# A change to a kernel

A Trainium2 kernel in Tile for eight cores. Each change is traced through the code before it is run; then its result is given, and at the end why.

## The inputs

From the reference program:

~~~python
kernel_name = 'mk_perceiver_d1_seqx_r2_7343de'
~~~

The reference program's inputs, by name, type and shape, before any split over the cores:

~~~text
x: bfloat16 [16, 64, 512]
ctx_1024: bfloat16 [16, 1601, 512]
L0_xattn_Wq: bfloat16 [512, 512]
L0_xattn_bq: bfloat16 [512]
L0_xattn_Wkv: bfloat16 [512, 1024]
L0_xattn_bkv: bfloat16 [1024]
L0_xattn_Wout: bfloat16 [512, 512]
L0_xattn_bout: bfloat16 [512]
L0_attn_Wq: bfloat16 [512, 512]
L0_attn_Wk: bfloat16 [512, 512]
L0_attn_Wv: bfloat16 [512, 512]
L0_attn_Wo: bfloat16 [512, 512]
L0_ffn_w1: bfloat16 [8, 2048, 512]
L0_ffn_w2: bfloat16 [8, 512, 1024]
L0_ffn_router_w: bfloat16 [8, 512]
~~~

## The kernel

This version passes the check below. Parts that the changes do not touch are left out, as marked.

~~~python
import ml_dtypes
import numpy as np
import concourse.bass as bass
from concourse import mybir
BF = mybir.dt.bfloat16
F32 = mybir.dt.float32
AF = mybir.ActivationFunctionType
ALU = mybir.AluOpType
AX = mybir.AxisListType
GROUPS = [list(range(8))]
SCALE = 32 ** -0.5
LC = 1601
NJ = 13
CAP = 256
L_MIN, L_MAX = 1e-18, 1e30
I16 = mybir.dt.int16
I32 = mybir.dt.int32
def input_shard_spec():
    a = ("core_a", "core_b", "hbm")
    return {
        "x": (a, None, None),
        "ctx_1024": (a, None, None),
        "L0_ffn_w1": (a, None, None),
        "L0_ffn_w2": (a, None, None),
    }
class K:
    pass
def constants():
    p = np.arange(128)
    cols = {}
    cols["ident"] = np.eye(128)
    cols["id64"] = (p[:, None] % 64 == np.arange(64)[None, :]) * 1.0
    cols["hm"] = (p[:, None] // 32 == np.arange(4)[None, :]) * 1.0
    cols["tri"] = (p[:, None] < np.arange(128)[None, :] % 64) * 1.0
    tok = np.zeros((128, 8, 2))
    tok[:64, :, 0] = p[:64, None] + 1
    tok[:64, :, 1] = 64 * np.arange(8)[None, :]
    cols["tok"] = tok.reshape(128, 16)
    cols["selm"] = (p[:, None] % 16 == 4 * np.arange(4)[None, :] + p[:, None] // 32) * 1.0
    cols["ones"] = np.ones((128, 128))
    cols["low"] = np.ones((128, 128)) * (p[:, None] < 64)
    cols["swap"] = (p[:, None] == (np.arange(128)[None, :] + 64) % 128) * 1.0
    where, off = {}, 0
    for n, v in cols.items():
        where[n] = (off, off + v.shape[1])
        off += v.shape[1]
    return np.concatenate(list(cols.values()), axis=1).astype(ml_dtypes.bfloat16), where
def setup(tc, ins, k):
    nc = tc.nc
    w = k.w
    pid = nc.sync.partition_id()
    k.wkv = [w.tile([128, 4, 128, 2], BF, name=f"wkv{g}") for g in range(4)]
    wkvs = ins["L0_xattn_Wkv"].rearrange("(k p) c -> p k c", p=128)
    k.ctxT = []
    for b in range(2):
        row = []
        for c in range(4):
            n = 512 if c < 3 else 80
            if b == 0 and c == 0:
                row.append([k.cx.tile([128, 4, 256], BF, name=f"ctxT0_0{i}") for i in range(2)])
            else:
                row.append(k.cx.tile([128, 4, n], BF, name=f"ctxT{b}_{c}"))
        k.ctxT.append(row)
    def load_ctx(b, c):
        t0, n = (c * 512, 512) if c < 3 else (LC - 80, 80)
        nc.sync.dma_start_transpose(out=k.ctxT[b][c][:], in_=ins["ctx_1024"][b, t0 : t0 + n, :])
    def load_wkv(g):
        nc.sync.dma_start(
            out=k.wkv[g][:].rearrange("p k c two -> p k (c two)"), in_=wkvs[:, :, g * 256 : (g + 1) * 256]
        )
    k.bkvrow = w.tile([1, 512, 2], BF, name="bkvrow")
    nc.scalar.dma_start(out=k.bkvrow[:], in_=ins["L0_xattn_bkv"].rearrange("(o c two) -> o c two", o=1, two=2))
    load_wkv(0)
    for i in range(2):
        nc.sync.dma_start_transpose(out=k.ctxT[0][0][i][:], in_=ins["ctx_1024"][0, i * 256 : (i + 1) * 256, :])
    for g in range(1, 4):
        load_wkv(g)
    k.xbt = w.tile([128, 512], BF, name="xbt")
    nc.sync.dma_start(out=k.xbt[:], in_=ins["x"].rearrange("b t c -> (b t) c"))
    table, where = constants()
    cst_d = nc.inline_tensor(table, name="cst_table")
    cst = w.tile([128, table.shape[1]], BF, name="cst")
    nc.sync.dma_start(out=cst[:], in_=cst_d[:, :])
    def const(n):
        return cst[:, where[n][0] : where[n][1]]
    k.ident, k.id64, k.hm = const("ident"), const("id64"), const("hm")
    k.tri, k.ones, k.selm, k.low = const("tri"), const("ones"), const("selm"), const("low")
    k.tok = const("tok").rearrange("p (c two) -> p c two", two=2)
    k.bq = w.tile([1, 512], BF, name="bq")
    nc.sync.dma_start(out=k.bq[:], in_=ins["L0_xattn_bq"].rearrange("(o c) -> o c", o=1))
    k.wq = w.tile([128, 4, 512], BF, name="wq")
    nc.sync.dma_start(out=k.wq[:], in_=ins["L0_xattn_Wq"].rearrange("(k p) c -> p k c", p=128))
    for c in range(1, 4):
        load_ctx(0, c)
    k.x16 = w.tile([64, 2, 512], BF, name="x16")
    nc.sync.dma_start(out=k.x16[:], in_=ins["x"].rearrange("b t c -> t b c"))
    k.rw = w.tile([8, 512], BF, name="rw")
    nc.sync.dma_start(out=k.rw[:], in_=ins["L0_ffn_router_w"][:, :])
    k.bout = w.tile([1, 512], BF, name="bout")
    nc.sync.dma_start(out=k.bout[:], in_=ins["L0_xattn_bout"].rearrange("(o c) -> o c", o=1))
    k.wo = w.tile([128, 4, 512], BF, name="wout")
    nc.sync.dma_start(out=k.wo[:], in_=ins["L0_xattn_Wout"].rearrange("(k p) c -> p k c", p=128))
    eye_d = nc.inline_tensor(np.eye(8).astype(ml_dtypes.bfloat16), name="eye_table")
    k.mine8 = w.tile([128, 8], BF, name="mine8")
    nc.sync.dma_start(out=k.mine8[:], in_=eye_d[bass.ds(pid, 1), :].to_broadcast([128, 8]))
    for c in range(2):
        load_ctx(1, c)
    k.lin = {}
    for nm in ("Wk", "Wv", "Wq", "Wo"):
        t = w.tile([128, 4, 512], BF, name="lin" + nm)
        nc.sync.dma_start_transpose(out=t[:], in_=ins["L0_attn_" + nm][:, :])
        k.lin[nm] = t
    for c in range(2, 4):
        load_ctx(1, c)
    k.w1T = w.tile([128, 4, 2048], BF, name="w1T")
    for i in range(4):
        nc.sync.dma_start_transpose(
            out=k.w1T[:, :, i * 512 : (i + 1) * 512], in_=ins["L0_ffn_w1"][0, i * 512 : (i + 1) * 512, :]
        )
    k.w2T = w.tile([128, 8, 512], BF, name="w2T")
    nc.sync.dma_start_transpose(out=k.w2T[:], in_=ins["L0_ffn_w2"][0])
    k.swap = w.tile([128, 128], F32, name="swap")
    k.wv = w.tile([128, 4, 512], BF, name="wv")
    for g in range(4):
        eng = nc.gpsimd if g < 2 else nc.vector
        eng.tensor_copy(k.wv[:, :, g * 128 : (g + 1) * 128], k.wkv[g][:, :, :, 1])
    nc.gpsimd.tensor_copy(k.swap[:], const("swap"))
    k.nhalf = w.tile([128, 1], F32, name="nhalf")
    nc.gpsimd.memset(k.nhalf[:], -0.5)
    k.one = w.tile([1, 128], BF, name="one")
    nc.vector.memset(k.one[:], 1.0)
    k.scrap = w.tile([1, 1], F32, name="scrap")
    nc.scalar.activation(k.scrap[:], k.one[:, 0:1], AF.Exp)
    for b in range(2):
        nc.gpsimd.memset(k.vbig[b][:, :, 32], 1.0)
    k.slot = w.tile([128, CAP], I16, name="slot")
    nc.gpsimd.iota(k.slot[:], pattern=[[1, CAP]], base=4096, channel_multiplier=0)
    k.iota = w.tile([128, 513], I16, name="iota")
    nc.gpsimd.iota(k.iota[:], pattern=[[1, 513]], base=0, channel_multiplier=0)
def rstd(tc, k, mv, tag):
    nc = tc.nc
    ve = k.t.tile([128, 2], F32, name="ve_" + tag, tag="ve")
    nc.vector.tensor_scalar(ve[:, 0:1], mv[:, 1:2], 1e-5, None, op0=ALU.add)
    nc.gpsimd.tensor_tensor(ve[:, 1:2], ve[:, 0:1], k.nhalf[:], op=ALU.pow)
    return ve[:, 1:2]
def layernorm(tc, k, src, dst, tag, wait, rest=None):
    nc = tc.nc
    st = k.t.tile([128, 2, nc.vector.BN_STATS_DIM], F32, name="st_" + tag, tag="st")
    nc.vector.bn_stats(st[:, 0, :], src)
    yield wait
    sp = k.psM.tile([128, nc.vector.BN_STATS_DIM], F32, name="stp", tag="c")
    nc.tensor.matmul(sp[:], lhsT=k.swap[:], rhs=st[:, 0, :], start=True, stop=True)
    nc.vector.tensor_copy(st[:, 1, :], sp[:])
    mv = k.t.tile([128, nc.vector.BN_AGGR_DIM], F32, name="mv_" + tag, tag="mv")
    nc.vector.bn_aggr(mv[:], st[:])
    rs = rstd(tc, k, mv, tag)
    done = nc.vector.tensor_scalar(dst, src, mv[:, 0:1], rs, op0=ALU.subtract, op1=ALU.mult)
    if rest is not None:
        full = k.t.tile([128, 256], F32, name="full", tag="full")
        off = k.t.tile([128, 1], F32, name="off", tag="off")
        nc.vector.scalar_tensor_tensor(off[:], mv[:, 0:1], -1.0, rs, op0=ALU.mult, op1=ALU.mult)
        nc.scalar.activation(full[:], src, AF.Identity, bias=off[:, 0:1], scale=rs)
        nc.vector.tensor_tensor(rest, full[:], dst, op=ALU.subtract)
    return done
def transpose2(tc, k, src, name):
    nc = tc.nc
    tp = k.psM.tile([128, 2, 128], BF, name="tp", tag="c")
    for j in range(2):
        nc.tensor.transpose(tp[:, j, :], src[:, j * 128 : (j + 1) * 128], k.ident)
    out = k.t.tile([128, 2, 128], BF, name=name, tag="xT")
    nc.vector.tensor_copy(out[:], tp[:])
    return out
def kt_cols(xT, kt):
    return xT[:, kt % 2, 64 * (kt // 2) : 64 * (kt // 2) + 64]
def queries(tc, k):
    nc = tc.nc
    bp = k.psM.tile([128, 4], F32, name="bqp", tag="c")
    for g in range(4):
# ... lines 179 to 185 left out
    k.bqc = k.w.tile([128, 4], F32, name="bqc")
    nc.vector.tensor_copy(k.bqc[:], bp[:])
    yield
    st = k.w.tile([128, nc.vector.BN_STATS_DIM], F32, name="st_q")
    nc.vector.bn_stats(st[:], k.xbt[:])
    mv = k.t.tile([128, nc.vector.BN_AGGR_DIM], F32, name="mv_q", tag="mv")
    nc.vector.bn_aggr(mv[:], st[:])
    rs = rstd(tc, k, mv, "q")
    xn = k.t.tile([128, 512], BF, name="xn1", tag="xn")
    nc.vector.tensor_scalar(xn[:], k.xbt[:], mv[:, 0:1], rs, op0=ALU.subtract, op1=ALU.mult)
    tp = k.psM.tile([128, 4, 128], BF, name="tpq", tag="c")
    for i in range(4):
        nc.tensor.transpose(tp[:, i, :], xn[:, i * 128 : (i + 1) * 128], k.ident)
    k.xnT = k.w.tile([128, 4, 128], BF, name="xn1T")
    nc.vector.tensor_copy(k.xnT[:], tp[:])
    yield
    k.QT = k.w.tile([128, 4, 2, 64], BF, name="QT")
    qp = k.psM.tile([128, 4, 128], F32, name="qp", tag="c")
# ... lines 204 to 212 left out
    nc.vector.tensor_tensor(
        k.QT[:].rearrange("p g b t -> p g (b t)"),
        qp[:],
        k.bqc[:].unsqueeze(2).to_broadcast([128, 4, 128]),
        op=ALU.add,
    )
def key_bias(tc, k):
    nc = tc.nc
    p = k.psM.tile([128, 4], F32, name="bkp", tag="c")
# ... lines 222 to 229 left out
    k.bk32 = k.w.tile([128, 4], F32, name="bk32")
    nc.vector.tensor_copy(k.bk32[:], p[:])
def value_bias(tc, k):
    nc = tc.nc
    p = k.psM.tile([128, 512], F32, name="bvp", tag="c")
    nc.tensor.matmul(p[:], lhsT=k.one[:], rhs=k.bkvrow[:, :, 1], start=True, stop=True)
    k.bv = k.w.tile([128, 512], BF, name="bv")
    nc.scalar.activation(k.bv[:], p[:], AF.Copy)
def residual(tc, k, b, dst, stop):
    nc = tc.nc
    for i, (l, r) in enumerate(((k.ident[0:64, 0:64], k.x16[:, b, :]), (k.ones[0:1, 0:64], k.bout[:]))):
        for hh in range(2):
            nc.tensor.matmul(
                dst[64 * hh : 64 * hh + 64, :],
                lhsT=l,
                rhs=r[:, hh * 256 : (hh + 1) * 256],
                start=(i == 0),
                stop=(stop and i == 1),
                skip_group_check=True,
            )
def attention(tc, k, b, mid=lambda: None):
    nc = tc.nc
    KT, V = k.KT[b], k.V[b]
    spent = [0]
    def cost(ns):
        ns, spent[0] = ns + spent[0], 0
        return ns
    def kproj(c, gs):
        src = k.ctxT[b][c]
        for g in gs:
            p = k.psM.tile([128, 512], F32, name="kp", tag="kv")
            parts = [(p[:], src)] if type(src) is not list else [(p[:, i * 256 : (i + 1) * 256], src[i]) for i in range(2)]
            for dst, part in parts:
                for kt in range(4):
                    nc.tensor.matmul(
                        dst, lhsT=k.wkv[g][:, kt, :, 0], rhs=part[:, kt, :], start=(kt == 0), stop=(kt == 3)
                    )
                    if kt == (1 if len(parts) == 1 else 3) and part is parts[0][1]:
                        yield cost(525)
            nc.scalar.activation(
# ... lines 270 to 272 left out
    def kproj_tail():
        p = k.psM.tile([128, 4, 65], F32, name="kp", tag="kv")
# ... lines 275 to 283 left out
        nc.vector.tensor_tensor(
            KT[:, :, 1536:LC], p[:], k.bk32[:].unsqueeze(2).to_broadcast([128, 4, 65]), op=ALU.add
        )
    def vproj(jt):
        c = jt // 4
        s0, n = ((jt % 4) * 128, 128) if jt < 12 else (15, 65)
        src = k.ctxT[b][c]
        if type(src) is list:
            src, s0 = src[jt // 2], s0 % 256
        p = k.psM.tile([128, 512], F32, name="vp", tag="kv")
        for kt in range(4):
# ... lines 295 to 297 left out
            if kt == 1:
                yield cost(525)
        nc.vector.tensor_tensor(V[0:n, jt, :], p[0:n, :], k.bv[0:n, :], op=ALU.add)
    def scores(u):
        jts = [2 * u, 2 * u + 1] if u < 6 else [12]
        n = 128 if u < 6 else 65
        m = len(jts)
        S = k.psA.tile([128, 4, 2, 4, 64], F32, name="S", tag="S")
# ... lines 306 to 315 left out
        P = k.pp.tile([128, 4, 2, 4, 64], BF, name="P", tag="P")
        for a in range(m) if b == 1 else (slice(0, m),):
            nc.scalar.activation(P[0:n, :, a], S[0:n, :, a], AF.Exp, scale=SCALE)
        return P, jts, n
# ... lines 320 to 328 left out
    OL = None
    Ps, sums = [], []
    for u, (jts, c, gs) in enumerate(plan):
# ... lines 332 to 342 left out
        if u == 2:
            OL = k.psA.tile([128, 2, 4, 64], F32, name=f"O{b}", tag="O")
# ... lines 345 to 361 left out
        elif b == 0:
            a = k.pp.tile([128, 4, 4, 64], BF, name="A", tag="A", bufs=4)
            nc.vector.tensor_tensor(a[:], P[:, :, 0], P[:, :, 1], op=ALU.add)
            sums.append(a[:])
            if u % 2 == 1:
                a = k.pp.tile([128, 4, 4, 64], BF, name="A", tag="A", bufs=4)
                nc.vector.tensor_tensor(a[:], sums[-2], sums[-1], op=ALU.add)
                sums[-2:] = [a[:]]
    def last():
        P, ts, n = Ps.pop()
        for a in sums:
            denominators(k, OL, 128, a)
        denominators(k, OL, n, P[0:n, :, 0])
        pv(k, OL, V, ts[0], n, P[0:n, :, 0])
        return normalise(tc, k, OL)
    return last
def pv(k, OL, V, jt, n, P):
    for g in range(4):
        for r in range(4):
            h = 4 * g + r
            k.nc.tensor.matmul(
                OL[32 * r : 32 * r + 32, 0, g, :],
                lhsT=V[0:n, jt, 32 * h : 32 * h + 32],
                rhs=P[:, r, g, :],
                start=(jt == 0 and g == 0),
                stop=(jt == 12 and g == 3),
                skip_group_check=True,
            )
def denominators(k, OL, n, P):
    for r in range(4):
        k.nc.tensor.matmul(
            OL[32 * r : 32 * r + 32, 1].rearrange("p g q -> p (g q)"),
            lhsT=k.ones[0:n, 0:32],
            rhs=P[:, r].rearrange("p g q -> p (g q)"),
            start=False,
            stop=False,
            skip_group_check=True,
        )
def normalise(tc, k, OL):
    nc = tc.nc
    ri = k.t.tile([128, 4, 64], F32, name="ri", tag="ri")
    O = k.t.tile([128, 4, 64], F32, name="Os", tag="full")
    OT = k.t.tile([128, 2, 4, 64], BF, name="OT", tag="OT")
    for h in range(2):
        g = slice(2 * h, 2 * h + 2)
        nc.vector.reciprocal(ri[:, g], OL[:, 1, g])
        nc.vector.tensor_tensor(OT[:, 0, g], OL[:, 0, g], ri[:, g], op=ALU.mult)
    nc.vector.tensor_tensor(O[:], OL[:, 0], ri[:], op=ALU.mult)
    nc.vector.tensor_tensor(OT[:, 1], O[:], OT[:, 0], op=ALU.subtract)
    return OT, ri
def softmax_flag(tc, k, ri, dst):
    nc = tc.nc
    sums = k.t.tile([128, 2], F32, name="lsum", tag="lsum")
    scrap = k.t.tile([128, 4, 64], BF, name="lscrap", tag="lscrap")
    minus = k.t.tile([128, 1], F32, name="lminus", tag="lminus")
    nc.vector.memset(minus[:], -1.0)
    nc.scalar.activation(scrap[:], ri[:], AF.Identity, bias=minus[:, 0:1], accum_out=sums[:, 0:1])
    nc.scalar.activation(scrap[:], ri[:], AF.Sign, scale=L_MAX, bias=minus[:, 0:1], accum_out=sums[:, 1:2])
    ok = k.t.tile([128, 2], F32, name="lok", tag="lok")
    nc.vector.tensor_scalar(ok[:, 0:1], sums[:, 0:1], 1 / L_MIN, None, op0=ALU.is_lt)
    nc.vector.scalar_tensor_tensor(ok[:, 1:2], sums[:, 1:2], 255.5, ok[:, 0:1], op0=ALU.is_gt, op1=ALU.mult)
    nc.vector.tensor_scalar(dst, ok[:, 1:2], -1.0, 1.0, op0=ALU.mult, op1=ALU.add)
def featuremap(tc, k, src, dst, shape, tag, alone):
    nc = tc.nc
    mn = k.t.tile(shape, F32, name="fm_mn" + tag, tag="fm_mn" + tag)
    if alone:
        nc.scalar.activation(mn[:], src, AF.Relu, scale=-1.0)
    else:
        nc.vector.tensor_scalar(mn[:], src, 0.0, -1.0, op0=ALU.min, op1=ALU.mult)
    ex = k.t.tile(shape, F32, name="fm_ex" + tag, tag="fm_ex" + tag)
    nc.scalar.activation(ex[:], mn[:], AF.Exp, scale=-1.0)
    nc.vector.scalar_tensor_tensor(dst, src, 0.0, ex[:], op0=ALU.max, op1=ALU.add)
def run(steps):
    while True:
        try:
            next(steps)
        except StopIteration as done:
            return done.value
class Fill:
    def __init__(self, steps):
        self.steps, self.debt, self.result, self.done = steps, 0, None, False
    def take(self, ns):
        self.debt += ns
        while self.debt > 0 and not self.done:
            try:
                self.debt -= next(self.steps)
            except StopIteration as end:
                self.result, self.done = end.value, True
    def finish(self):
        self.take(1e9)
        return self.result
def weave(steps, fill, least=-1e9):
    while True:
        try:
            ns = next(steps)
            fill.debt = max(fill.debt, least)
            fill.take(ns)
        except StopIteration as done:
            return done.value
def chain(tc, k, b, OT, ri, X=None):
    nc = tc.nc
    ps = k.psM
    alone = X is not None
    t2 = "kv" if alone else "c"
    def stage(bank, lhs, rhs, first, n=4):
        for i in range(n):
            for hh in range(2):
                nc.tensor.matmul(
                    bank[64 * hh : 64 * hh + 64, :],
                    lhsT=lhs(i),
                    rhs=rhs[:, i % 4, hh * 256 : (hh + 1) * 256],
                    start=(first and i == 0),
                    stop=(i == n - 1),
                    skip_group_check=True,
                )
    if alone:
        residual(tc, k, b, X, False)
    yield 1500 if alone else 2400
    if alone:
        x1 = X
        stage(X, lambda i: OT[:, i // 4, i % 4, :], k.wo, False, 8)
    else:
        xp = ps.tile([128, 256], F32, name="xp", tag="c")
        residual(tc, k, b, xp, False)
        stage(xp, lambda i: OT[:, i // 4, i % 4, :], k.wo, False, 8)
        x1 = k.t.tile([128, 256], F32, name="x1", tag="x1")
        nc.vector.tensor_copy(x1[:], xp[:])
    xn = k.t.tile([128, 256], BF, name="xn2", tag="xn")
    yield from layernorm(tc, k, x1[:], xn[:], f"a{b}", 600 if alone else 1600)
    yield 1700 if alone else 2000
    xT = transpose2(tc, k, xn, "xn2T")
    yield 450
    kp = ps.tile([128, 256], F32, name="lkp", tag=t2)
    stage(kp, lambda i: kt_cols(xT, i), k.lin["Wk"], True)
    kf = k.t.tile([128, 256], BF, name="kf", tag="kf")
    featuremap(tc, k, kp[:], kf[:], [128, 256], "k", alone)
    if not alone:
        yield 1300
    vp = ps.tile([128, 256], F32, name="lvp", tag=t2)
    stage(vp, lambda i: kt_cols(xT, i), k.lin["Wv"], True)
    vb = k.vbig[b]
    nc.scalar.activation(vb[:, :, 0:32], vp[:].rearrange("p (h d) -> p h d", d=32), AF.Copy)
    if not alone:
        yield 800
    qp = ps.tile([128, 4, 64], F32, name="lqp", tag="c")
    for g in range(4):
        for kt in range(4):
            nc.tensor.matmul(
                qp[:, g, :],
                lhsT=k.lin["Wq"][:, kt, g * 128 : (g + 1) * 128],
                rhs=kt_cols(xT, kt),
                start=(kt == 0),
                stop=(kt == 3),
            )
    qf = k.t.tile([128, 4, 64], BF, name="qf", tag="qf")
    featuremap(tc, k, qp[:], qf[:], [128, 4, 64], "q", alone)
    yield 400 if alone else 1500
    kvbd = k.t.tile([128, 4, 4, 33], BF, name="kvbd", tag="kvbd")
    hm = k.hm.unsqueeze(1).unsqueeze(3).to_broadcast([128, 2, 4, 33])
    for hh in range(2):
        h0 = 64 * hh
        if not alone and hh == 1:
            yield 500
        kvp = ps.tile([128, 2, 4, 33], F32, name="kvp", tag=t2)
        for j in range(2):
            nc.tensor.matmul(
                kvp[:, j].rearrange("p h d -> p (h d)"),
                lhsT=kf[h0 : h0 + 64, j * 128 : (j + 1) * 128],
                rhs=vb[h0 : h0 + 64, 4 * j : 4 * j + 4, :].rearrange("p h d -> p (h d)"),
                start=True,
                stop=True,
            )
        nc.vector.tensor_tensor(kvbd[:, 2 * hh : 2 * hh + 2], kvp[:], hm, op=ALU.mult)
    yield 900
    npm = ps.tile([128, 2, 4, 33], F32, name="npm", tag=t2)
    for j in range(2):
        for hh in range(2):
            nc.tensor.matmul(
                npm[64 * hh : 64 * hh + 64, j].rearrange("p h d -> p (h d)"),
                lhsT=qf[:, 2 * hh + j, :],
                rhs=kvbd[:, 2 * hh + j].rearrange("p h d -> p (h d)"),
                start=True,
                stop=True,
            )
    rd = k.t.tile([128, 2, 4], F32, name="rd", tag="rd")
    nc.vector.tensor_scalar(rd[:], npm[:, :, :, 32], 1e-6, None, op0=ALU.add)
    nc.vector.reciprocal(rd[:], rd[:])
    at = k.t.tile([128, 256], BF, name="at", tag="at")
    normed = nc.vector.tensor_tensor(
        at[:].rearrange("p (j h d) -> p j h d", j=2, h=4),
        npm[:, :, :, 0:32],
        rd[:].unsqueeze(3).to_broadcast([128, 2, 4, 32]),
        op=ALU.mult,
    )
    pay = k.t.tile([128, 10], BF, name="pay", tag="pay")
    with tc.issue_after(normed.ins):
        softmax_flag(tc, k, ri, pay[:, 8:9])
    yield 1000 if alone else 1700
    aT = transpose2(tc, k, at, "aT")
    yield 450 if alone else 900
    if alone:
        x2 = X
        stage(X, lambda i: kt_cols(aT, i), k.lin["Wo"], False)
    else:
        op = ps.tile([128, 256], F32, name="lop", tag="c")
        stage(op, lambda i: kt_cols(aT, i), k.lin["Wo"], True)
        x2 = k.t.tile([128, 256], F32, name="x2", tag="x2")
        nc.vector.tensor_add(x2[:], op[:], x1[:])
    x3 = k.t.tile([128, 256], BF, name="x3", tag="x3")
    x3r = k.t.tile([128, 256], BF, name="x3r", tag="x3r")
# ... lines 572 to 574 left out
    else:
        nc.gpsimd.tensor_copy(k.x2l[b][:], x2[:])
    nc.gpsimd.tensor_copy(pay[:, 9:10], k.w2T[:, 7, 511:512])
    yield 2100 if alone else 2000
    tp = ps.tile([128, 2, 2, 128], BF, name="tp3", tag="c")
# ... lines 580 to 584 left out
    x3T = k.t.tile([128, 2, 2, 128], BF, name="xn3T", tag="xn3T")
# ... lines 586 to 589 left out
def allgather(tc, k, every, mine, pat):
    with tc.collective(replica_groups=GROUPS, shared_outs=[every], sems=1) as cc:
        (r,) = cc.sems
        inc = cc.remote_dma_broadcast_einops(every, mine, remote_sem=r, repeat=pat)
        cc.wait_inc(r, inc, acquire=[every])
def gather_tokens(tc, k, evx, evm, x3, pay):
    with tc.collective(replica_groups=GROUPS, shared_outs=[evx[:], evm[:]], sems=2) as cc:
        a, m = cc.sems
        pat = "R p f -> S p R f"
        inc_x = cc.remote_dma_broadcast_einops(evx[:], x3[:], remote_sem=a, repeat=pat)
        inc_m = cc.remote_dma_broadcast_einops(evm[:], pay[:], remote_sem=m, repeat=pat)
        cc.wait_inc(a, inc_x, acquire=[evx[:]])
        cc.wait_inc(m, inc_m, acquire=[evm[:]])
def alltoall(tc, k, recv, send, pat):
    with tc.collective(replica_groups=GROUPS, shared_outs=[recv], sems=1) as cc:
        (r,) = cc.sems
        inc = cc.remote_dma_broadcast_einops(recv, send, remote_sem=r, rearrange=pat)
        cc.wait_inc(r, inc, acquire=[recv])
def router(tc, k, xTs, sel):
    nc = tc.nc
    gp = k.psM.tile([128, 8], F32, name="gp", tag="c")
    for hh in range(2):
        for i, xT in enumerate(xTs):
            for kt in range(4):
                nc.tensor.matmul(
                    gp[64 * hh : 64 * hh + 64, :],
                    lhsT=kt_cols(xT, kt),
                    rhs=k.rwT[:, kt, :],
# ... lines 618 to 621 left out
    mx = k.t.tile([128, 8], F32, name="mx", tag="mx")
    nc.vector.max(mx[:], lg[:])
    nc.vector.tensor_scalar(sel, lg[:], mx[:, 1:2], None, op0=ALU.is_ge)
    sh = k.t.tile([128, 8], F32, name="sh", tag="sh")
    nc.vector.tensor_scalar(sh[:], lg[:], mx[:, 0:1], None, op0=ALU.subtract)
    ex = k.t.tile([128, 8], F32, name="rex", tag="rex")
    sm = k.t.tile([128, 1], F32, name="rsm", tag="rsm")
    nc.scalar.activation(ex[:], sh[:], AF.Exp, accum_out=sm[:])
    return sel, ex, sm
def combine_weights(tc, k, b, route):
    nc = tc.nc
    sel, ex, sm = route
    nc.vector.reciprocal(sm[:], sm[:])
    cb = k.t.tile([128, 8], F32, name="cb", tag="cb")
    nc.vector.tensor_tensor(cb[:], sel, ex[:], op=ALU.mult)
    nc.vector.tensor_scalar(cb[:], cb[:], sm[:, 0:1], 0.5, op0=ALU.mult, op1=ALU.mult)
    D = k.D[b]
    for e in range(8):
        nc.gpsimd.tensor_scalar(D[:, e, :], k.id64, cb[:, e : e + 1], None, op0=ALU.mult)
    return D
def positions(tc, k, f, ev):
    nc = tc.nc
    tmp = f.tile([128, 8, 8], BF, name="seltmp", tag="seltmp")
    nc.vector.tensor_tensor(
        tmp[:], ev[:, :, 0:8], k.mine8[:].unsqueeze(1).to_broadcast([128, 8, 8]), op=ALU.mult
    )
    mn = f.tile([128, 8], F32, name="mine", tag="mine")
    nc.vector.tensor_reduce(mn[:], tmp[:], axis=AX.X, op=ALU.add)
    mb = f.tile([128, 2, 8], BF, name="mineb", tag="mineb")
    nc.vector.tensor_copy(mb[:, 0, :], mn[:])
    inc = f.tile([128, 8], F32, name="minc", tag="minc")
    nc.vector.tensor_tensor_scan(inc[:], k.ones[:, 0:8], mn[:], 0.0, op0=ALU.mult, op1=ALU.add)
    last = nc.vector.tensor_tensor(mb[:, 1, :], inc[:], mn[:], op=ALU.subtract)
    return mn, mb, last
def slots(tc, k, f, mask, ps, tag, half=lambda ins: None):
    nc = tc.nc
    mn, mb, _ = mask
    pp = ps.tile([128, 24], F32, name="posp", tag=tag, bufs=1)
    nc.tensor.matmul(pp[:, 0:8], lhsT=k.tri, rhs=mb[:, 0, :], start=True, stop=False)
    nc.tensor.matmul(pp[:, 0:8], lhsT=k.low, rhs=mb[:, 1, :], start=False, stop=True)
    pos = f.tile([128, 8], F32, name="pos", tag="pos")
    nc.vector.scalar_tensor_tensor(pos[:], mn[:], 4096.0, pp[:, 0:8], op0=ALU.mult, op1=ALU.add)
    oh = f.tile([128, 8, CAP], BF, name="oh", tag="oh", bufs=1)
    for c in range(8):
        made = nc.vector.tensor_scalar(oh[:, c, :], k.slot[:], pos[:, c : c + 1], None, op0=ALU.is_equal)
        if c == 3:
            half(made.ins)
    return oh, made
def token_map(tc, k, f, oh, ps, tag, bufs=2):
    nc = tc.nc
    ns = CAP // 128
    tp = ps.tile([128, ns, 2], F32, name="tokp", tag=tag, bufs=bufs)
# ... lines 674 to 682 left out
    tk = f.tile([128, ns], F32, name="tk", tag="tk")
    nc.vector.tensor_reduce(tk[:], tp[:], axis=AX.X, op=ALU.add)
    oht = f.tile([128, ns, 512], BF, name="oht", tag="oht", bufs=1)
    for st in range(ns):
        nc.vector.tensor_scalar(oht[:, st, :], k.iota[:, 1:513], tk[:, st : st + 1], None, op0=ALU.is_equal)
    return oht
def general_flag(tc, k, f, b, ev, ps, tag):
    nc = tc.nc
    se = f.tile([128, 16], BF, name="flagin", tag="flagin")
    ne = f.tile([128, 8], F32, name="flagn", tag="flagn")
    nc.vector.tensor_reduce(ne[:], ev[:, :, 0:8].rearrange("p c e -> p e c"), axis=AX.X, op=ALU.add)
    nc.vector.tensor_copy(se[:, 0:8], ne[:])
    nc.vector.tensor_copy(se[:, 8:16], ev[:, :, 8])
    fp = ps.tile([128, 16], F32, name="flagp", tag=tag, bufs=1)
    nc.tensor.matmul(fp[:], lhsT=k.ones, rhs=se[:], start=True, stop=True)
    fl = f.tile([1, 16], F32, name="flagf", tag="flagf")
    nc.vector.tensor_scalar(fl[:, 0:8], fp[0:1, 0:8], 2.0 * CAP, None, op0=ALU.is_gt)
    nc.vector.tensor_scalar(fl[:, 8:16], fp[0:1, 8:16], 0.0, None, op0=ALU.is_gt)
    nc.vector.tensor_reduce(k.flag[0:1, b : b + 1], fl[:], axis=AX.X, op=ALU.add)
def ffn_gather(tc, k, ev, oh, f, banks, dve=True):
    nc = tc.nc
    xs = f.tile([128, 2, 2, CAP], BF, name="xs", tag="xs", bufs=1)
    gx = [ps.tile([128, 2, CAP], F32, name=f"gx{dh}", tag=tag) for dh, (ps, tag) in enumerate(banks)]
    for dt in range(2):
        for c in range(8):
            for dh in range(2):
# ... lines 709 to 716 left out
                )
            if c == 7 and not dve:
                for dh in range(2):
                    nc.scalar.activation(xs[:, dh, dt], gx[dh][:, dt], AF.Copy)
# ... lines 721 to 726 left out
def ffn_hidden(tc, k, b, xs):
    nc = tc.nc
    f = k.f2
    y = f.tile([128, 8, CAP], BF, name="y", tag="y", bufs=1)
    for i in range(8):
        gp = k.psF.tile([128, CAP], F32, name="gate", tag="g")
        up = k.psF.tile([128, CAP], F32, name="up", tag="u")
# ... lines 734 to 744 left out
        th = f.tile([128, CAP], BF, name="th", tag="th")
        nc.scalar.activation(th[:], gp[:], AF.Tanh, scale=0.5)
        sg = f.tile([128, CAP], F32, name="sg", tag="sg")
        nc.vector.scalar_tensor_tensor(sg[:], th[:], 1.0, gp[:], op0=ALU.add, op1=ALU.mult)
        if b == 0 and i < 7:
            us = f.tile([128, CAP], F32, name="us", tag="us")
            nc.scalar.activation(us[:], up[:], AF.Copy)
            nc.gpsimd.tensor_tensor(y[:, i, :], sg[:], us[:], op=ALU.mult)
        else:
            nc.vector.tensor_tensor(y[:, i, :], sg[:], up[:], op=ALU.mult)
    return y
def ffn_out(tc, k, b, y, oht):
# ... lines 757 to 759 left out
    yo = f.tile([128, ns, 512], BF, name="yo", tag="yo", bufs=1)
    for st in range(ns):
        o2 = k.psF.tile([128, 512], F32, name="o2", tag="gu"[st % 2])
# ... lines 763 to 772 left out
    send = k.fy.tile([128, 8, 256], BF, name="ysend", tag="ysend", bufs=1)
    for half in range(2):
        zs = [k.psF.tile([128, 2, 256], F32, name="z", tag="gu"[i]) for i in range(2)]
        for st in range(ns):
            for i in range(2):
                for ci in range(2):
                    c = half * 4 + i * 2 + ci
                    for hh in range(2):
                        nc.tensor.matmul(
                            zs[i][64 * hh : 64 * hh + 64, ci, :],
                            lhsT=oht[:, st, c * 64 : (c + 1) * 64],
                            rhs=yo[:, st, hh * 256 : (hh + 1) * 256],
                            start=(st == 0 and ci == 0),
                            stop=(st == ns - 1 and ci == 1),
# ... lines 787 to 796 left out
def finish(tc, k, b, recv, D, out, ps, tag):
    nc = tc.nc
    fp = ps.tile([128, 256], F32, name="fp", tag=tag, bufs=1)
    for e in range(8):
        for hh in range(2):
            h0 = 64 * hh
            nc.tensor.matmul(
                fp[h0 : h0 + 64, :],
# ... lines 805 to 809 left out
    fin = k.fy.tile([128, 256], BF, name="fin", tag="fin")
    nc.vector.tensor_add(fin[:], fp[:], k.x2l[b][:])
    fe = k.fy.tile([128, 8, 256], BF, name="fe", tag="fe", bufs=1)
    allgather(tc, k, fe[:], fin[:], "R p f -> S p R f")
    ov = out.rearrange("(R b) t (hh f) -> b hh t R f", b=2, hh=2)
    for hh in range(2):
        nc.sync.dma_start(out=ov[b, hh], in_=fe[64 * hh : 64 * hh + 64])
PIECES = ((0, 256), (256, 128), (384, 128))
def ffn_out_split(tc, k, y, oht, recvs, cc):
# ... lines 819 to 821 left out
    for j, (c0, n) in enumerate(PIECES):
        yo.append(f.tile([128, 2, n], BF, name=f"yo{j}", tag=f"yos{j}", bufs=1))
        send.append(f.tile([128, 8, n // 2], BF, name=f"ysend{j}", tag=f"ysend{j}", bufs=1))
    def second(j, st):
        c0, n = PIECES[j]
        o2 = k.psF.tile([128, n], F32, name="o2", tag="gu"[st])
# ... lines 828 to 839 left out
    def scatter(j):
        m = PIECES[j][1] // 2
        z = [k.psF.tile([128, 4, m], F32, name="z", tag="gu"[i]) for i in range(2)]
# ... lines 843 to 872 left out
def finish_split(tc, k, b, j, recv, fin, fe, cc):
# ... lines 874 to 876 left out
    for q in range(2):
        h0 = 64 * q
        fp = k.psM.tile([128, m], F32, name="fp", tag="kv")
# ... lines 880 to 896 left out
def slow_attention(tc, k, b):
    nc = tc.nc
    KT, V = k.KT[b], k.V[b]
    mx = k.sl.tile([64, 16, 4], F32, name="smx", tag="smx")
    for g in range(4):
        for r in range(4):
            for c in range(4):
                n = 512 if c < 3 else 65
                sp = k.psM.tile([64, 512], F32, name="sp", tag="kv")
# ... lines 906 to 913 left out
    nm = k.sl.tile([64, 16], F32, name="snm", tag="snm")
    nc.vector.reduce_max(nm[:], mx[:], axis=AX.X)
    nc.vector.tensor_scalar(nm[:], nm[:], -1.0, None, op0=ALU.mult)
    hl = k.sl.tile([64, 4, 2, 16], BF, name="shl", tag="shl")
# ... lines 918 to 921 left out
    mt = k.psM.tile([128, 64], BF, name="smt", tag="kv")
    nc.tensor.transpose(mt[:], hl[:].rearrange("q i j h -> q (i j h)"), k.ident[0:64, 0:64])
    mbd = k.sl.tile([128, 4, 64], BF, name="smbd", tag="smbd")
    mts = k.sl.tile([128, 64], BF, name="smts", tag="smts")
    nc.vector.tensor_copy(mts[:], mt[:])
    nc.vector.tensor_tensor(
        mbd[:],
        mts[:].unsqueeze(1).to_broadcast([128, 4, 64]),
        k.selm.unsqueeze(2).to_broadcast([128, 4, 64]),
        op=ALU.mult,
    )
    O = k.psS.tile([128, 2, 4, 64], F32, name="sO", tag="sO")
    for jt in range(NJ):
        n = 128 if jt < 12 else 65
        S = k.psS.tile([128, 4, 512], F32, name="sS", tag="sS")
        for r in range(4):
            nc.tensor.matmul(
# ... lines 939 to 941 left out
                start=True,
                stop=False,
                skip_group_check=True,
            )
        for g in range(4):
            for r in range(4):
                nc.tensor.matmul(
                    S[0:n, r, g * 64 : (g + 1) * 64],
                    lhsT=KT[32 * r : 32 * r + 32, g, jt * 128 : jt * 128 + n],
                    rhs=k.QT[32 * r : 32 * r + 32, g, b, :],
                    start=False,
                    stop=(g == 3),
                    skip_group_check=True,
                )
        P = k.sl.tile([128, 4, 256], BF, name="sP", tag="sP")
# ... lines 957 to 961 left out
def dense_ffn(tc, k, b, ev):
    nc = tc.nc
    xa = k.sl.tile([128, 2, 2, 8, 64], BF, name="xa", tag="xa")
    for c in range(8):
        tp = k.psM.tile([128, 2, 128], BF, name="dtp", tag="kv")
# ... lines 967 to 971 left out
    y = k.sl.tile([128, 8, 512], BF, name="dy", tag="dy")
    for i in range(8):
        gp = k.psM.tile([128, 512], F32, name="dgate", tag="kv")
        up = k.psS.tile([128, 512], F32, name="dup", tag="sO")
# ... lines 976 to 984 left out
        th = k.sl.tile([128, 512], BF, name="dth", tag="dth")
        nc.scalar.activation(th[:], gp[:], AF.Tanh, scale=0.5)
        sg = k.sl.tile([128, 512], F32, name="dsg", tag="dsg")
        nc.vector.scalar_tensor_tensor(sg[:], th[:], 1.0, gp[:], op0=ALU.add, op1=ALU.mult)
        nc.vector.tensor_tensor(y[:, i, :], sg[:], up[:], op=ALU.mult)
    send = k.sl.tile([128, 8, 256], BF, name="dsend", tag="dsend")
    for c in range(8):
        o2 = k.psM.tile([128, 256], F32, name="do2", tag="kv")
        for kt in range(8):
            for hh in range(2):
                nc.tensor.matmul(
                    o2[64 * hh : 64 * hh + 64, :],
                    lhsT=y[:, kt, c * 64 : (c + 1) * 64],
                    rhs=k.w2T[:, kt, hh * 256 : (hh + 1) * 256],
                    start=(kt == 0),
                    stop=(kt == 7),
# ... lines 1001 to 1003 left out
def slow_path(tc, k, out):
    for b in range(2):
        OT, ri = slow_attention(tc, k, b)
        X = k.psS.tile([128, 256], F32, name="sX", tag="sO") if b == 1 else None
        x3, pay, route = run(chain(tc, k, b, OT, ri, X))
        ev = k.sl.tile([128, 8, 256], BF, name="sev", tag="sev")
        evm = k.sl.tile([128, 8, 10], BF, name="sevm", tag="sevm")
        gather_tokens(tc, k, ev, evm, x3, pay)
        D = combine_weights(tc, k, b, route)
        send = dense_ffn(tc, k, b, ev)
        recv = k.sl.tile([128, 8, 256], BF, name="srecv", tag="srecv")
        alltoall(tc, k, recv[:], send[:], "R p S f -> S p R f")
        k.fy = k.sl
        finish(tc, k, b, recv, D, out, k.psM, "c")
def kernel(tc, ins, outs):
# ... lines 1019 to 1026 left out
    ):
        k.w, k.t = w, t
        class PS:
            def tile(self, shape, dt, name, tag, bufs=None):
                return psM0.tile(shape, dt, name=name, tag=tag, bufs=2 if tag == "kv" else 1)
        k.psM = PS()
        k.x2l = [w.tile([128, 256], BF, name=f"x2l{b}") for b in range(2)]
        k.D = [w.tile([128, 8, 64], BF, name=f"D{b}") for b in range(2)]
        k.vbig = [w.tile([128, 8, 33], BF, name=f"vbig{b}") for b in range(2)]
        k.KT = [w.tile([128, 4, LC], BF, name=f"KT{b}") for b in range(2)]
        k.V = [w.tile([128, NJ, 512], BF, name=f"V{b}") for b in range(2)]
        k.flag = w.tile([1, 2], F32, name="flag")
        flagi = w.tile([1, 1], I32, name="flagi")
        with tc.sbuf_pool(name="f1", bufs=1) as f1:
            k.f1 = f1
            evs = [f1.tile([128, 8, 256], BF, name=f"ev{b}") for b in range(2)]
            evm = [f1.tile([128, 8, 10], BF, name=f"evm{b}") for b in range(2)]
            with (
                tc.sbuf_pool(name="cx", bufs=1) as cx,
                tc.psum_pool(name="psA", bufs=1) as psA,
                tc.sbuf_pool(name="pp", bufs=2) as pp,
            ):
                k.cx, k.psA, k.pp = cx, psA, pp
                setup(tc, ins, k)
                order = tc.manual_schedule(engines={mybir.EngineType.PE})
                with order:
                    warm = psM0.tile([128, 512], F32, name="warm", tag="c")
                    wz = pp.tile([128, 512], BF, name="wz", tag="P")
# ... lines 1055 to 1074 left out
                    rp = k.psM.tile([128, 4, 8], BF, name="rwp", tag="c")
                    for kt in range(4):
                        nc.tensor.transpose(rp[:, kt, :], k.rw[:, kt * 128 : (kt + 1) * 128], k.ident[0:8, 0:8])
                    k.rwT = w.tile([128, 4, 8], BF, name="rwT")
# ... lines 1079 to 1083 left out
                    def mid():
                        gx0.append(ffn_gather(tc, k, evs[0], oh0, f1, [(k.psM, "kv"), (k.psM, "kv")], False))
                        for i in range(8):
                            next(gx0[0])
                    att1 = Fill(attention(tc, k, 1, mid))
                    att1.take(1800)
                    OT, ri = last()
                    x3, pay, route = weave(chain(tc, k, 0, OT, ri), att1, 0)
                    gather_tokens(tc, k, evs[0], evm[0], x3, pay)
                    combine_weights(tc, k, 0, route)
                    att1.debt = 0
                    att1.take(900)
                    mask = positions(tc, k, f1, evm[0])
                    with tc.issue_after(mask[2].ins):
                        att1.take(2000)
                    def half(ins):
                        with tc.issue_after(ins):
                            att1.debt = 0
                            att1.take(1000)
                    oh0, made = slots(tc, k, f1, mask, k.psM, "c", half)
                    with tc.issue_after(made.ins):
                        last = att1.finish()
                    OT, ri = last()
            with (
                tc.psum_pool(name="psF", bufs=2, reuse_waits="tile") as psF,
                tc.sbuf_pool(name="fy", bufs=2, reuse_waits="tile") as fy,
            ):
                k.psF, k.fy, k.f2 = psF, fy, fy
                recv0 = fy.tile([128, 8, 256], BF, name="yrecv0", bufs=1)
                rsplit = [
                    fy.tile([128, 8, n // 2], BF, name=f"yrecv1{j}", bufs=1) for j, (_, n) in enumerate(PIECES)
                ]
                def first():
                    xs = yield from gx0[0]
                    y = yield from ffn_hidden(tc, k, 0, xs)
                    oht0 = token_map(tc, k, f1, oh0, psF, "u")
                    yield 500
                    return (yield from ffn_out(tc, k, 0, y, oht0))
                with tc.manual_schedule(engines={mybir.EngineType.PE}):
                    fill = Fill(first())
                    X = psF.tile([128, 256], F32, name="X", tag="f", bufs=1)
                    x3, pay, route = weave(chain(tc, k, 1, OT, ri, X), fill, 0)
                    gather_tokens(tc, k, evs[1], evm[1], x3, pay)
                    combine_weights(tc, k, 1, route)
                    fill.debt = 0
                    fill.take(2600)
                    mask = positions(tc, k, fy, evm[1])
                    oh1, _ = slots(tc, k, fy, mask, k.psM, "c")
                    fill.debt = 0
                    fill.take(700)
                    xs1 = run(ffn_gather(tc, k, evs[1], oh1, fy, [(k.psM, "kv"), (k.psM, "kv")]))
                    send = fill.finish()
                    alltoall(tc, k, recv0[:], send[:], "R p S f -> S p R f")
                    oht1 = token_map(tc, k, fy, oh1, k.psM, "c")
                    hidden = ffn_hidden(tc, k, 1, xs1)
                    for i in range(8):
                        next(hidden)
                    general_flag(tc, k, fy, 0, evm[0], k.psM, "kv")
                    for i in range(8):
                        next(hidden)
                    general_flag(tc, k, fy, 1, evm[1], k.psM, "kv")
                    nc.vector.tensor_tensor(k.flag[:, 0:1], k.flag[:, 0:1], k.flag[:, 1:2], op=ALU.add)
                    nc.vector.tensor_copy(flagi[:], k.flag[:, 0:1])
                    for i in range(6):
                        next(hidden)
                    finish(tc, k, 0, recv0, k.D[0], out, psF, "f")
                    y1 = run(hidden)
                    fins = [fy.tile([128, n], BF, name=f"fin1{j}", bufs=1) for j, (_, n) in enumerate(PIECES)]
                    fes = [evs[0][:, :, c0 % 256 : c0 % 256 + n] for c0, n in PIECES]
                    ov = out.rearrange("(R b) t c -> b t R c", b=2)[1]
                    bufs = [a[:] for a in rsplit] + [evs[0][:]]
                    with tc.collective(replica_groups=GROUPS, shared_outs=bufs, sems=2 * len(PIECES)) as cc:
                        ffn_out_split(tc, k, y1, oht1, rsplit, cc)
                        for j in range(len(PIECES)):
                            finish_split(tc, k, 1, j, rsplit[j], fins[j], fes[j], cc)
                    for j in range(2):
                        eng = nc.scalar if j == 0 else nc.sync
                        eng.dma_start(out=ov[:, :, j * 256 : (j + 1) * 256], in_=evs[0][64 * j : 64 * j + 64])
        flag = nc.values_load(flagi[0:1, 0:1], min_val=0, max_val=64)
        with tc.If(flag > 0):
            with tc.psum_pool(name="psS", bufs=1) as psS0, tc.sbuf_pool(name="sl", bufs=1) as sl0:
                class One:
                    def __init__(self, pool):
                        self.pool = pool
                    def tile(self, shape, dt, name, tag, bufs=None):
                        return self.pool.tile(shape, dt, name=name, tag=tag, bufs=1)
                k.psS, k.sl = One(psS0), One(sl0)
                slow_path(tc, k, out)
~~~

## The check

Each version is built for the chip and then run in the instruction-level simulator with its race detector on. The run must end, and the outputs must be finite and agree with the reference within bounds. A version can fail by a data race, a semaphore race, a deadlock, NaN or inf, wrong values, a read of memory that it has not written, or a refusal by the build. The simulator fills memory that was never written with NaN and refuses most reads of bytes that still belong to an earlier tile. Tile gives a tile its slot at its first write; tiles of one tag take their slots in the order in which the code first writes them, while other ready work may be reordered; a deadlock over slots is found when the kernel is built. The race detector takes semaphore waits and drains, with what follows from them, as order. Queue order serves between TensorE's matmuls and transposes, except in the row-tile case below; on another engine it does not order a compute instruction's write after an earlier compute instruction's read, whatever the distance. It also counts as data races, when nothing orders them, two engines on one PSUM bank and 32-partition quadrant, reads included; two matmuls from different row tiles of one tiling mode into one bank and quadrant; and two Pool instructions in which different Q7 cores both read or both write the same 16 partitions, the cores being counted from each operand's start partition. A wait on an engine's compute instruction covers its earlier compute instructions. Most reads of SBUF or PSUM bytes last written under another tensor's name are refused, padding included.

## Change 1, to the kernel above

~~~diff
--- before.py
+++ after.py
@@ -65,12 +65,12 @@
         t0, n = (c * 512, 512) if c < 3 else (LC - 80, 80)
         nc.sync.dma_start_transpose(out=k.ctxT[b][c][:], in_=ins["ctx_1024"][b, t0 : t0 + n, :])
     def load_wkv(g):
-        nc.sync.dma_start(
+        nc.scalar.dma_start(
             out=k.wkv[g][:].rearrange("p k c two -> p k (c two)"), in_=wkvs[:, :, g * 256 : (g + 1) * 256]
         )
+    load_wkv(0)
     k.bkvrow = w.tile([1, 512, 2], BF, name="bkvrow")
     nc.scalar.dma_start(out=k.bkvrow[:], in_=ins["L0_xattn_bkv"].rearrange("(o c two) -> o c two", o=1, two=2))
-    load_wkv(0)
     for i in range(2):
         nc.sync.dma_start_transpose(out=k.ctxT[0][0][i][:], in_=ins["ctx_1024"][0, i * 256 : (i + 1) * 256, :])
     for g in range(1, 4):
@@ -98,6 +98,16 @@
     nc.sync.dma_start(out=k.rw[:], in_=ins["L0_ffn_router_w"][:, :])
     k.bout = w.tile([1, 512], BF, name="bout")
     nc.sync.dma_start(out=k.bout[:], in_=ins["L0_xattn_bout"].rearrange("(o c) -> o c", o=1))
+    xh = k.cx.tile([128, 2, 256], BF, name="xh")
+    for hh in range(2):
+        c = slice(hh * 256, (hh + 1) * 256)
+        nc.sync.dma_start(out=xh[64 * hh : 64 * hh + 64, 0, :], in_=ins["x"][0, :, c])
+        nc.sync.dma_start(
+            out=xh[64 * hh : 64 * hh + 64, 1, :],
+            in_=ins["L0_xattn_bout"].rearrange("(o c) -> o c", o=1)[:, c].to_broadcast([64, 256]),
+        )
+    k.xres = k.cx.tile([128, 256], F32, name="xres")
+    nc.gpsimd.tensor_tensor(k.xres[:], xh[:, 0, :], xh[:, 1, :], op=ALU.add)
     k.wo = w.tile([128, 4, 512], BF, name="wout")
     nc.sync.dma_start(out=k.wo[:], in_=ins["L0_xattn_Wout"].rearrange("(k p) c -> p k c", p=128))
     eye_d = nc.inline_tensor(np.eye(8).astype(ml_dtypes.bfloat16), name="eye_table")
@@ -482,10 +492,14 @@
         stage(X, lambda i: OT[:, i // 4, i % 4, :], k.wo, False, 8)
     else:
         xp = ps.tile([128, 256], F32, name="xp", tag="c")
-        residual(tc, k, b, xp, False)
-        stage(xp, lambda i: OT[:, i // 4, i % 4, :], k.wo, False, 8)
+        if k.xres is None:
+            residual(tc, k, b, xp, False)
+        stage(xp, lambda i: OT[:, i // 4, i % 4, :], k.wo, k.xres is not None, 8)
         x1 = k.t.tile([128, 256], F32, name="x1", tag="x1")
-        nc.vector.tensor_copy(x1[:], xp[:])
+        if k.xres is None:
+            nc.vector.tensor_copy(x1[:], xp[:])
+        else:
+            nc.vector.tensor_add(x1[:], xp[:], k.xres[:])
     xn = k.t.tile([128, 256], BF, name="xn2", tag="xn")
     yield from layernorm(tc, k, x1[:], xn[:], f"a{b}", 600 if alone else 1600)
     yield 1700 if alone else 2000
@@ -1168,4 +1182,5 @@
                     def tile(self, shape, dt, name, tag, bufs=None):
                         return self.pool.tile(shape, dt, name=name, tag=tag, bufs=1)
                 k.psS, k.sl = One(psS0), One(sl0)
+                k.xres = None
                 slow_path(tc, k, out)
~~~

### Trace

1. The hunks in order.
 - `load_wkv` changes its issuing queue from `nc.sync` to `nc.scalar`. It writes `wkv0`..`wkv3`, same shapes.
 - `load_wkv(0)` moves ahead of the `bkvrow` load.
 - `setup` adds `xh` [128,2,256] BF and `k.xres` [128,256] F32 in pool `cx`, four DMAs into `xh`, and one Pool add.
 - `chain`, not-alone branch: `residual` becomes conditional, `stage` gets `first = k.xres is not None`, and the copy to `x1` becomes `tensor_add` with `k.xres`. Bank: `xp`, tag "c".
 - `kernel`: `k.xres = None` before `slow_path`.

2. The queue change. Is a plain HWDGE load from ACT legal here, and can it disturb the transposes still on `nc.sync`? The source and tile keep their dtype, so no cast arises. The Trainium skill's DMA page says that a DMA issued from ACT is HWDGE like one from SP, and that a transpose next to ordinary DMAs needs nothing. All `dma_start_transpose` calls remain on SP, so there is still one transposing stream. No conflict.

3. Does anything rely on the old SP order between `wkv` and `ctxT`? Readers are `lhsT=k.wkv[g][:, kt, :, 0]` in `kproj` and `kproj_tail`, and the copies `k.wkv[g][:, :, :, 1]` on Pool and Vector. Each reads a tile written by one DMA, and Tile places that DMA's semaphore wait. `wkv{g}` has four names, each with its own slot in `w`, so no load waits for a release. The ACT queue therefore cannot stall at its start on something behind it. Closed for order and for deadlock.

4. `bkvrow` after `load_wkv(0)`: each is an independent load into its own tile. `load_wkv` is defined above the call, and `k.wkv` and `wkvs` before that. Closed.

5. The `xh` writes, by hand.
 - hh=0: `c = slice(0, 256)`; `xh[0:64, 0, :]` from `ins["x"][0, :, 0:256]`, shape [64,256]; `xh[0:64, 1, :]` from bout[:, 0:256], [1,256] broadcast to [64,256].
 - hh=1: `slice(256, 512)`; partitions 64..127 and columns 256..511.

 `x16` is [64,2,512] from "b t c -> t b c", so x[0] is [64,512] and the shapes match. Both inputs already load into BF tiles through SP without a cast, so `xh` needs none. Every destination element is named once; the broadcast repeats only the source, which the DMA page allows. The four writes cover all 128×2×256 elements.

6. Does `c = slice(...)` in `setup` leak? `load_ctx(b, c)` and `load_wkv(g)` take parameters, and later loops, such as `for c in range(2)`, rebind `c` before use. It does not leak.

7. The Pool add: `nc.gpsimd.tensor_tensor(k.xres[:], xh[:, 0, :], xh[:, 1, :], op=ALU.add)`. All operands are SBUF, both inputs [128,256] from partition 0, output F32 from partition 0. GpSimd never touches PSUM here. The ordinary path computes in fp32, and the output is not low precision. Each Q7 core uses its own 16 partitions, as do the neighbouring Pool copies and memsets starting at partition 0. It waits for four DMAs, which wait on nothing from Pool. No cycle and no cross-core sharing.

8. Space: `xh` is 1024 B per partition and `xres` 1024 B, so +2048. Is the limit near? Sums with 32 B padding:
 - `w`, visible tiles: projection and FFN weights, inputs, constants and small tiles up to `bv` about 76704; `x2l` 1024; `D` 2048; `vbig` 1088; `KT` 25664; `V` 26624; flags and `rwT` 128; total 133280.
 - `f1`: `ev` 8192, `evm` 320, `oh` 4096, `xs` 2048, `oht` 2048, small tiles 288; total 16992.
 - `cx`: 2 × 12928 = 25856.
 - `pp`: `P` 2 × 4096, `A` 4 × 2048; total 16384.
 - `t`: 16384 per buffer for the visible tags.

 With one buffer in `t` the sum is 208896, and 210944 after the change. The SBUF page gives about 208 KiB, leaving about 1,900. The buffer count of `t` (lines 1019 to 1026) is left out, so the total is not certain. What is visible fits, with a thin margin; a build refusal stays a small possibility. The later `fy` phase and the slow path do not hold `cx`, so they do not grow.

9. The accumulation in `xp`. Fast b=0 has `k.xres` as a tile, so `residual` is skipped and `first=True`. Does every bit get cleared properly?
 - i=0, hh=0: start=True on partitions 0..63, clearing quadrants 0 and 1 of the bank.
 - i=0, hh=1: start=True on 64..127, clearing quadrants 2 and 3 only.
 - i=4: `rhs=k.wo[:, 0, ...]`, `lhsT=OT[:, 1, 0, :]`, start=False, accumulates.
 - i=7: stop=True.

 The PSUM page states that a first matmul clears the bank only on the quadrants it writes, so the hh=1 start does not erase hh=0's sum. `n=8` is passed as the fifth positional argument, after `first`. The count holds.

10. Value: `nc.vector.tensor_add(x1[:], xp[:], k.xres[:])`. Partition 64·hh+t holds x[0,t,256·hh+j] + bout[256·hh+j], the layout `residual` gave with `lhsT=k.ident[0:64,0:64]`, `rhs=r[:, hh*256:...]` and the ones row. Here b=0 and xres uses x[0], so the batch matches. One operand is PSUM and one SBUF, so the one-PSUM-input rule holds. Later `x2 = op + x1` carries the residual exactly once. Only fp32 addition order changes.

11. Slot of `xp`: tag "c" has one buffer. Its first write was `residual`'s first matmul and is now `stage`'s. No yield lies between them, so no filled-in `attention` code can claim "c" there. The order of first writes is unchanged, and Tile adds the wait for `OT`. No new slot cycle.

12. Lifetime of `xres`: chain 0 is run to completion by `weave(chain(tc, k, 0, OT, ri), att1, 0)` inside the `cx` block, so the read comes before that pool closes. Later `fy` tiles on those bytes wait for the release. Does any later call reach the stale handle? Chain 1 passes `X`, hence `alone`, whose branch never names `k.xres` and still calls `residual(tc, k, b, X, False)`. In the slow path `k.xres = None` precedes `slow_path`, so b=0 runs `residual` with `first=False` and the plain copy, as before. Closed by the None assignment.

13. `residual` still has its inputs: `k.x16`, `k.bout`, `k.ident` and `k.ones` stay loaded. Fewer PE instructions in chain 0 remove reads of these inputs, and no semaphore was written by hand for them.

14. Weighing. No certain fault appears. The riskiest new access is the Vector read of `k.xres`, a `cx` tile, and it is closed by chain 0 finishing inside the `cx` block together with `k.xres = None` for the slow path. The thin space margin with left-out pool lines is the remaining doubt. The forecast is a pass.

Verdict before the run: it passes the check (chance of passing: 88 in 100).

### Result

The version passed the check.

## Why change 1 passed

A near version deadlocked:

~~~text
concourse.bass_interp.DeadlockException: Deadlock detected!
Tile gate_1977 (needed by I-1979, InstMatmult from kernel.py::745) is waiting for a slot of tag 'g' of pool 'psF' (bufs=2); all of that tag's slots are held by gate_1915, gate_1951.
If the tiles on a line above must be live at the same time, raise bufs= for their tag or give some of them another tag.
Core 0, ins I-1878, BassTilePoolBoundary (release boundary of pool cx) from kernel.py::1054 deadlocked waiting for instruction I-3659, InstTensorTensor from kernel.py::497 to complete in instruction I-1878
[cut]
~~~

From that version to this one:

~~~diff
--- before.py
+++ after.py
@@ -493,7 +493,12 @@
     else:
         xp = ps.tile([128, 256], F32, name="xp", tag="c")
-        stage(xp, lambda i: OT[:, i // 4, i % 4, :], k.wo, True, 8)
+        if k.xres is None:
+            residual(tc, k, b, xp, False)
+        stage(xp, lambda i: OT[:, i // 4, i % 4, :], k.wo, k.xres is not None, 8)
         x1 = k.t.tile([128, 256], F32, name="x1", tag="x1")
-        nc.vector.tensor_add(x1[:], xp[:], k.xres[:])
+        if k.xres is None:
+            nc.vector.tensor_copy(x1[:], xp[:])
+        else:
+            nc.vector.tensor_add(x1[:], xp[:], k.xres[:])
     xn = k.t.tile([128, 256], BF, name="xn2", tag="xn")
     yield from layernorm(tc, k, x1[:], xn[:], f"a{b}", 600 if alone else 1600)
@@ -1178,3 +1183,4 @@
                         return self.pool.tile(shape, dt, name=name, tag=tag, bufs=1)
                 k.psS, k.sl = One(psS0), One(sl0)
+                k.xres = None
                 slow_path(tc, k, out)
~~~

`k.xres` lives in `cx`, which closes before the `psF`/`fy` block, yet `slow_path` calls `chain` again with b=0 and `X` as None, the not-alone branch. The danger is a second read of `k.xres` there. `k.xres = None` before `slow_path(tc, k, out)` prevents it: Python traces that call with `residual` and the plain copy, so the last reader of the `cx` tile is chain 0, woven to its end inside the `cx` block.

The near version lacks that line and always issues `nc.vector.tensor_add(x1[:], xp[:], k.xres[:])`. Its message shows the release boundary of `cx` waiting for I-3659, an InstTensorTensor from kernel.py::497, which by the diff's line numbers is that add. It is numbered after I-1979, a gate matmul traced once `cx` has closed, so it is the slow-path add: no other call after the close takes the not-alone branch. That add comes after the FFN, whose `fy` tiles likely need the bytes `cx` must give up. With these blocked, gate tiles are not freed: `gate_1915` and `gate_1951` hold both 'g' slots and `gate_1977` waits. The rule, from the message: a pool's release boundary waits for its tiles' readers, and a reader traced after the pool's close can end in a cycle. Nothing reaches a chip from that version.

The fast path is right because `first` is True exactly when `k.xres` supplies the residual, so x and the bias are added once.

The trace in hindsight. The forecast was right. Step 12 decided it: chain 0 ends inside the `cx` block, chain 1 is alone and never names `k.xres`, and `k.xres = None` keeps the slow path from it. It asked about a stale handle and did not say that the failure would be a build deadlock at the release of `cx`, which the near version's message shows. The sums recount: 133280 for the `w` tiles, 16384 for `t`, 208896 in all and 210944 after the change, against about 208 KiB. Step 8 rested on the left-out buffer count of `t`; the passing build settles that the tiles fit.

To carry over. When a tile from a pool that closes early is stored on a shared object, check every later traced call of the function that reads it, including calls inside a runtime `If`: a read traced after the close can hold up the pool's release and deadlock the build.
